# A change to a kernel

A Trainium2 kernel in raw Bass. Each change is traced through the code before it is run; then its result is given, and at the end why.

## The inputs

From the reference program:

~~~python
kernel_name = 'mk_lm_tower_d1_tok_ids2048_r4_72dcc9'
~~~

The reference program's inputs, by name, type and shape:

~~~text
x: int32 [32, 256]
L0_tok_weight: float32 [32000, 512]
L0_tok_extra: float32 [4, 512]
L0_attn_W_act: float32 [512, 1024]
L0_attn_W_val: float32 [512, 512]
L0_attn_W_rec: float32 [512, 1024]
L0_ffn_weight: float32 [512, 512]
L0_ffn_rram_variation: float32 [512, 512]
~~~

## The kernel

This version passes the check below. Parts that the changes do not touch are left out, as marked.

~~~python
from contextlib import ExitStack
import numpy as np
import concourse.bass as bass
from concourse import mybir
ALU = mybir.AluOpType
ACT = mybir.ActivationFunctionType
AX = mybir.AxisListType
F32 = mybir.dt.float32
F16 = mybir.dt.float16
I32 = mybir.dt.int32
P = 128
BATCH, SEQ, DIM, VOCAB, EXTRA = 32, 256, 512, 32000, 4
TOKENS = BATCH * SEQ
BLOCK = 512
NBLK = TOKENS // BLOCK
NSEQ = BLOCK // SEQ
TT = BLOCK // P
KT = DIM // P
PAIRS = KT // 2
SLOTS = 5
EPS = 1e-5
X_SCALE = 256.0
KV_SCALE = 2.0 ** 14
W_EXP = 13
EXP_MASK = 0x7F800000
MAGIC = 1.5 * 2.0 ** 23
TWO_PI = float(np.float32(2 * np.pi))
HALF_PI = float(np.float32(np.pi / 2))
PI_IN = 3.1415925
X_THRESHOLD, W_THRESHOLD, W_LEVEL = 0.33, 0.2, 0.6
D1, E, D3 = range(3)
ODD_FIRST = (1, 0, 3, 2)
def phase_steps():
    steps, total = np.zeros(SEQ, np.float32), 0.0
# ... lines 35 to 41 left out
def tower_kernel(nc, ids, table, w_act, w_val, w_rec, w_ffn, w_var, steps, out):
    with ExitStack() as ctx:
        def sb(name, shape, dt=F32):
            return ctx.enter_context(nc.sbuf_tensor(name, shape, dt))
        def sem(name):
            return ctx.enter_context(nc.semaphore(name))
        bank = [ctx.enter_context(nc.psum_tensor(f"bank{b}", [P, 512], F32)) for b in range(8)]
        step_row = sb("step_row", [P, SEQ])
        half = sb("half", [P, 2, TT])
        half_pi = sb("half_pi", [P, 1])
        ids_i = sb("ids_i", [P, TOKENS // P], I32)
        over = sb("over", [P, TOKENS // P], I32)
        rows = sb("rows", [P, TOKENS // P], I32)
        wact = [sb(f"wact_{n}", [P, 3, KT, DIM], F16) for n in ("hi", "lo")]
        wrec = [sb(f"wrec_{n}", [P, 3, KT, DIM], F16) for n in ("hi", "lo")]
        wval = [sb(f"wval_{n}", [P, KT, DIM], F16) for n in ("hi", "lo")]
        wffn = [sb(f"wffn_{n}", [P, KT, DIM], F16) for n in ("hi", "lo")]
# ... lines 59 to 65 left out
        z, ab, cd = [chain[:, n, :, :, :] for n in range(3)]
        kv_both = sb("kv", [P, 2, PAIRS, 2, BLOCK], F16)
        kv = [kv_both[:, n, :, :, :] for n in range(2)]
        r4 = sb("r4", [P, TT, DIM])
# ... lines 70 to 75 left out
        std = sb("std", [P, TT])
# ... lines 77 to 79 left out
        act_nat = chain[:, 0:2, :, :, :].rearrange("p n r c t -> p (n r c t)")
        act_sum = cd.rearrange("p r c t -> p (r c t)")
        rec_nat = h[:, 3:5, :, :].rearrange("p n t d -> p (n t d)")
        rec_sum = h[:, 2, :, :].rearrange("p t d -> p (t d)")
        val_nat = h[:, 3, :, :].rearrange("p t d -> p (t d)")
        var_nat = h[:, 4, :, :].rearrange("p t d -> p (t d)")
        ffn_nat = kv_both[:, :, :, :, :].rearrange("p n r c t -> p (n r c t)").bitcast(F32)
        sign = q[:, :, :].rearrange("p t d -> p (t d)")
        def two_tap(nat):
            return nat.rearrange("p (k j c) -> p k j c", k=KT, j=2)
        def by_k(flat):
            return flat.rearrange("p (k c) -> p k c", k=KT)
        ACT_W, REC_W, VAL_W, FFN_W = range(4)
        chunk_max = sb("chunk_max", [P, 2, KT])
        amax = sb("amax", [P, 4])
        amax_all = sb("amax_all", [P, 4])
        amax_pos = sb("amax_pos", [P, 4])
        pow2 = sb("pow2", [P, 4])
        wscale = sb("wscale", [P, 4])
        unscale = sb("unscale", [P, 4])
        UNSCALE = [2.0 ** -W_EXP / X_SCALE] * 2 + [2.0 ** -W_EXP / KV_SCALE, 2.0 ** -W_EXP * 0.5]
        s_ids, s_over, s_rows, s_steps = sem("s_ids"), sem("s_over"), sem("s_rows"), sem("s_steps")
        s_const, s_zero, s_marked = sem("s_constants"), sem("s_shift_zeroed"), sem("s_banks_marked")
        s_wact = [sem(f"s_wact_loaded{k}") for k in range(KT)]
        s_wrec = [sem(f"s_wrec_loaded{k}") for k in range(KT)]
        s_wval, s_wffn, s_wvar = sem("s_wval_loaded"), sem("s_wffn_loaded"), sem("s_wvar_loaded")
        s_chunk = [sem("s_act_chunk_max"), sem("s_rec_chunk_max")]
        s_amax = [sem(f"s_amax{w}") for w in range(4)]
        s_amaxall = [sem(f"s_amax_all{w}") for w in range(4)]
        s_sc = [sem(f"s_scale_steps{w}") for w in range(4)]
        s_wsum = [sem("s_act_sum"), sem("s_rec_sum")]
        s_whi = [sem(f"s_w_hi{w}") for w in range(4)]
        s_wlo = [sem(f"s_w_lo{w}") for w in range(4)]
        s_sign, s_level = sem("s_ffn_sign"), sem("s_ffn_level")
# ... lines 114 to 118 left out
        s_rstd, s_std, s_nb, s_thr = sem("s_rstd"), sem("s_std"), sem("s_nbias"), sem("s_thresholds")
# ... lines 120 to 126 left out
        s_z, s_zc, s_sq, s_sum = sem("s_z"), sem("s_z_clamped"), sem("s_z_squared"), sem("s_square_sum")
# ... lines 128 to 133 left out
        s_vps, s_t, s_h1 = sem("s_val_product"), sem("s_gated"), sem("s_h1")
# ... lines 135 to 140 left out
        LAST = NBLK - 1
        def has(j):
            return 0 <= j < NBLK
        @block.sync
        def _(sp):
            def load(nat, w, k, done):
                sp.dma_start(two_tap(nat)[:, k, :, :],
                             w.rearrange("(j k p) c -> k p j c", j=2, p=P)[k, :, :, :]).then_inc(done, 16)
            def shift(j):
                sp.wait_ge(s_xo, 2 * j + 2)
                if j > 0:
                    sp.wait_ge(s_d1, j)
                else:
                    sp.wait_ge(s_zero, 1)
                    sp.wait_ge(s_marked, 2)
                sp.dma_start(xs[1:113, :, :], xo[0:112, :, :]).then_inc(s_shift, 16)
                sp.dma_start(xs[113:128, :, :], xo[112:127, :, :]).then_inc(s_shift, 16)
            def x_transpose(j, kind, a):
                sp.wait_ge((s_hi, s_lo)[a][kind], j + 1)
                if j >= 2:
                    sp.wait_ge(s_rps, 4 * (j - 2) + 4)
                sp.dma_start_transpose(
                    xT[j % 2][a][:, kind, :, :, :].rearrange("p s k t -> p (s k) t"),
                    x16[a][:, kind, :, :].rearrange("p s c -> p (s c)")).then_inc(s_xT[kind][a], 16)
            def x_transposes(j):
                for kind in (E, D3, D1):
                    for a in range(2):
                        x_transpose(j, kind, a)
            def q_transpose(j, t):
                sp.wait_ge(s_q, 4 * j + t + 1)
                if j > 0:
                    sp.wait_ge(s_fps, 4 * (j - 1) + t + 1)
                sp.dma_start_transpose(qT[:, t, :, :], q[:, t, :]).then_inc(s_qT[t], 16)
            def store(j):
                sp.wait_ge(s_fin, 4 * j + 4)
                sp.dma_start(out_v[j, :, :, :],
                             h[:, j % SLOTS, :, :].rearrange("p (s e) d -> p s (e d)", e=2))\
                    .then_inc(s_out, 16)
            sp.dma_start(ids_i[:, :], ids[:, :]).then_inc(s_ids, 16)
            for k in range(KT):
                load(act_nat, w_act, k, s_wact[k])
            sp.dma_start(step_row[:, :], steps[:, :]).then_inc(s_steps, 16)
            shift(0)
            x_transposes(0)
            for i in range(NBLK):
                if has(i + 1):
                    shift(i + 1)
# ... lines 188 to 207 left out
        def _(pool):
            def gather(j):
                for t in range(TT):
                    pool.indirect_dma_start(
                        h[:, j % SLOTS, t, :], None, table,
                        bass.IndirectOffsetOnAxis(ap=rows[:, TT * j + t:TT * j + t + 1], axis=0),
                    ).then_inc(s_first[t] if j == 0 else s_gath[j % SLOTS], 16)
            def inverse_std(j):
                pool.wait_ge(s_ve[0], j + 1)
                pool.tensor_tensor(rstd[:, :], ve[0][:, :], half[:, 0, :], ALU.pow).then_inc(s_rstd, 1)
            def plain_std(j):
                pool.wait_ge(s_ve[1], j + 1)
                pool.tensor_tensor(std[:, :], ve[1][:, :], half[:, 1, :], ALU.pow).then_inc(s_std, 1)
            def weight_max(w):
                pool.wait_ge(s_amax[w], 1)
                pool.partition_all_reduce(amax_all[:, w:w + 1], amax[:, w:w + 1], P,
                                          bass.bass_isa.ReduceOp.max).then_inc(s_amaxall[w], 1)
            pool.memset(xs[:, :, :], 0.0).then_inc(s_zero, 1)
            pool.memset(half[:, 0, :], -0.5).then_inc(s_const, 1)
            pool.memset(half[:, 1, :], 0.5).then_inc(s_const, 1)
            pool.wait_ge(s_rows, 1)
            gather(0)
            weight_max(ACT_W)
            pool.wait_ge(s_const, 2)
            inverse_std(0)
            gather(1)
            weight_max(REC_W)
            inverse_std(1)
            for i in range(NBLK):
                if i == 0:
                    pool.wait_ge(s_wlo[REC_W], 3)
                    pool.dma_start(by_k(val_nat), w_val.rearrange("(k p) c -> p k c", p=P)).then_inc(s_wval, 16)
                    pool.dma_start(by_k(var_nat), w_var.rearrange("(k p) c -> p k c", p=P)).then_inc(s_wvar, 16)
                if i == 1:
                    pool.wait_ge(s_wlo[VAL_W], 1)
                if i == 2:
                    pool.wait_ge(s_wlo[FFN_W], 1)
                if has(i + 2):
                    if has(i - 3):
                        pool.wait_ge(s_out, 16 * (i - 2))
                    gather(i + 2)
                if i == 0:
                    weight_max(VAL_W)
                if i == 1:
                    weight_max(FFN_W)
                if has(i - 1):
                    plain_std(i - 1)
                if has(i + 2):
                    inverse_std(i + 2)
            for t in range(TT):
                pool.wait_ge(s_ve[1], LAST + t + 1)
                pool.tensor_tensor(std[:, t:t + 1], ve[1][:, t:t + 1], half[:, 1, t:t + 1], ALU.pow)\
                    .then_inc(s_std, 1)
        @block.tensor
        def _(pe):
            PARTS = ((0, 0), (0, 1), (1, 0))
            MOVING_LO_LAST = ((0, 0), (1, 0), (0, 1))
            WEIGHT_LO_LAST = ((0, 0), (0, 1), (1, 0))
# ... lines 266 to 282 left out
                                            skip_group_check=True)
                            n += 1
                return ins
            def act_product(i):
                for p in range(PAIRS):
                    if i > 0:
                        pe.wait_ge(s_rsig, 4 * (i - 1) + 2 * p + 2)
                    act_term(i, p, E, 0, 1).then_inc(s_ashare, 1)
                for p in range(PAIRS):
                    pe.wait_ge(s_acopy, 2 * i + p + 1)
                    act_term(i, p, D3, 1, 2).then_inc(s_aps, 1)
                    act_term(i, p, D1, 0, 3).then_inc(s_aps, 1)
            def rec_term(i, s, kind, e, c_first):
                n = 0
                for a, b in WEIGHT_LO_LAST:
                    if i == 0 and s == 0 and a == 0:
                        pe.wait_ge((s_whi, s_wlo)[b][REC_W], c_first)
                    for k in range(KT):
                        ins = pe.matmul(bank[4 + 2 * s + e][:, :], xT[i % 2][a][:, kind, s, k, :],
# ... lines 302 to 326 left out
            def ffn_product(j, t):
                if j == 0 and t == 0:
                    pe.wait_ge(s_whi[FFN_W], 1)
                    pe.wait_ge(s_wlo[FFN_W], 1)
                pe.wait_ge(s_qT[t], 16 * (j + 1))
                n = 0
                for k in range(KT):
                    for b in (0, 1):
                        ins = pe.matmul(bank[t][:, :], qT[:, t, k, :], wffn[b][:, k, :],
                                        start=(n == 0), stop=(n == 2 * KT - 1))
                        n += 1
                ins.then_inc(s_fps, 1)
            pe.wait_ge(s_zero, 1)
            for b in (5, 7):
                pe.matmul(bank[b][:, :], xs[:, 0, 0:P // 2].bitcast(F16), xs[:, 1, 0:DIM // 2].bitcast(F16),
                          start=True, stop=True).then_inc(s_marked, 1)
            for i in range(NBLK):
                act_product(i)
                if has(i - 1):
                    pe.wait_ge(s_kvlo, i)
                    for t in range(TT):
                        val_product(i - 1, t)
                rec_product(i)
                if has(i - 2):
                    for t in range(TT):
                        pe.wait_ge(s_t, 4 * (i - 1) + t + 1)
                        ffn_product(i - 2, t)
            for t in range(TT):
                pe.wait_ge(s_fin, 4 * (LAST - 2) + t + 1)
                pe.wait_ge(s_t, 4 * (LAST - 1) + t + 1)
                ffn_product(LAST - 1, t)
            pe.wait_ge(s_kvlo, NBLK)
            for t in range(TT):
                pe.wait_ge(s_fin, 4 * (LAST - 1) + t + 1)
# ... lines 361 to 365 left out
        def _(act):
            def load(nat, w, k, done):
                act.dma_start(two_tap(nat)[:, k, :, :],
                              w.rearrange("(j k p) c -> k p j c", j=2, p=P)[k, :, :, :]).then_inc(done, 16)
            def weight_hi(w, dst, src):
                act.activation(dst, src, ACT.Identity, scale=wscale[:, w:w + 1]).then_inc(s_whi[w], 1)
# ... lines 372 to 374 left out
            def norm_odd(j):
                act.wait_ge(s_nb, j + 1)
                if j > 0:
                    act.wait_ge(s_lo[D3], j)
                for s in range(NSEQ):
                    norm(j, 2 * s + 1, xo[:, s, :], s_xo)
            def norm_even(j):
                if j > 0:
                    act.wait_ge(s_lo[D1], j)
                for s in range(NSEQ):
                    norm(j, 2 * s, xe[:, s, :], s_xe)
            def x_hi(j, kind):
                src, ready, count = {E: (xe, s_xe, 2 * j + 2), D3: (xo, s_d3, j + 1), D1: (xe, s_d1, j + 1)}[kind]
                act.wait_ge(ready, count)
                if j > 0:
                    act.wait_ge(s_xT[kind][0], 16 * j)
                act.activation(x16[0][:, kind, :, :], src[:, :, :], ACT.Copy).then_inc(s_hi[kind], 1)
            def act_copy(i, p):
                act.wait_ge(s_ashare, 2 * i + p + 1)
                if i == 0:
                    act.wait_ge(s_marked, p + 1)
                act.activation(bank[5 + 2 * p][:, :], bank[4 + 2 * p][:, :], ACT.Copy).then_inc(s_acopy, 1)
            def rec_copy(i, s):
                act.wait_ge(s_rshare, 2 * i + s + 1)
                act.activation(bank[5 + 2 * s][:, :], bank[4 + 2 * s][:, :], ACT.Copy).then_inc(s_rcopy, 1)
            def z_sigmoid(i, n):
                p, e = n // 2, 1 - n % 2
                if i > 0 and n == 0:
                    act.wait_ge(s_kvlo, i)
                act.wait_ge(s_aps, 4 * i + n + 1)
                act.activation(z[:, p, :, :].rearrange("p c (m e) -> p c m e", e=2)[:, :, :, e],
                               bank[4 + 2 * p + e][:, :].rearrange("p (c m) -> p c m", c=2),
                               ACT.Sigmoid, scale=unscale[:, ACT_W:ACT_W + 1]).then_inc(s_z, 1)
# ... lines 408 to 413 left out
            def kv_hi(j):
                act.wait_ge(s_parts, 2 * j + 2)
                if j > 0:
                    act.wait_ge(s_vps, 4 * j)
                act.activation(kv[0].rearrange("p r c (m e q) -> p (r c m) e q", m=NSEQ, e=2),
                               z.rearrange("p r c (m q e) -> p (r c m) e q", m=NSEQ, e=2),
                               ACT.Copy).then_inc(s_kvhi, 1)
            def rec_sigmoid(i, n):
                t = ODD_FIRST[n]
                if i > 0:
                    act.wait_ge(s_h1, 4 * (i - 1) + t + 1)
                act.wait_ge(s_rps, 4 * i + n + 1)
                act.activation(r4[:, t, :], bank[4 + t][:, :], ACT.Sigmoid,
                               scale=unscale[:, REC_W:REC_W + 1]).then_inc(s_rsig, 1)
            for k in range(KT):
                act.wait_ge(s_wact[k], 16)
            for k in range(KT):
                load(rec_nat, w_rec, k, s_wrec[k])
            act.dma_start(by_k(ffn_nat), w_ffn.rearrange("(k p) c -> p k c", p=P)).then_inc(s_wffn, 16)
            act.wait_ge(s_sc[ACT_W], 4)
            act.wait_ge(s_wsum[0], KT)
            weight_hi(ACT_W, wact[0][:, E, :, :], by_k(act_sum))
            norm_odd(0)
            norm_even(0)
            x_hi(0, E)
            weight_hi(ACT_W, wact[0][:, D3, :, :], two_tap(act_nat)[:, :, 1, :])
            x_hi(0, D3)
            weight_hi(ACT_W, wact[0][:, D1, :, :], two_tap(act_nat)[:, :, 0, :])
            x_hi(0, D1)
            for i in range(NBLK):
                first = i == 0
                if has(i + 1) and not first:
                    norm_odd(i + 1)
                act_copy(i, 0)
                if has(i + 1) and not first:
                    norm_even(i + 1)
                act_copy(i, 1)
                if has(i - 1):
                    kv_hi(i - 1)
                if has(i + 1) and not first:
                    x_hi(i + 1, E)
                if has(i - 1):
                    squares(i - 1)
                if first:
                    act.wait_ge(s_sc[REC_W], 4)
                    act.wait_ge(s_wsum[1], KT)
                    weight_hi(REC_W, wrec[0][:, E, :, :], by_k(rec_sum))
                    weight_hi(REC_W, wrec[0][:, D3, :, :], two_tap(rec_nat)[:, :, 1, :])
                    weight_hi(REC_W, wrec[0][:, D1, :, :], two_tap(rec_nat)[:, :, 0, :])
                    act.wait_ge(s_wlo[ACT_W], 3)
                z_sigmoid(i, 0)
                z_sigmoid(i, 1)
                if has(i + 1) and not first:
                    x_hi(i + 1, D3)
                z_sigmoid(i, 2)
                if has(i + 1) and not first:
                    x_hi(i + 1, D1)
                z_sigmoid(i, 3)
                if first:
                    norm_odd(1)
                    norm_even(1)
                act.wait_ge(s_zc, 2 * i + 2)
                act.activation(ab, z, ACT.Square).then_inc(s_sq, 1)
                if first:
                    x_hi(1, E)
                act.preload_act_table_set("natural_log_exp_and_others")
                act.activation(cd, z, ACT.Ln).then_inc(s_lnz, 1)
                act.wait_ge(s_sum, i + 1)
                act.activation(ab[:, :, 0, :], ab[:, :, 0, :], ACT.Ln).then_inc(s_lns, 1)
                if first:
                    x_hi(1, D3)
                    x_hi(1, D1)
                rec_copy(i, 0)
                rec_copy(i, 1)
                act.wait_ge(s_mod, 4 * i + 4)
                act.activation(ab[:, :, 1, :], ab[:, :, 1, :], ACT.Exp, scale=0.5).then_inc(s_exp, 1)
                act.preload_act_table_set("sigmoid_and_others")
                act.wait_ge(s_diff, i + 1)
# ... lines 492 to 494 left out
                if first:
                    act.wait_ge(s_sc[VAL_W], 4)
                    weight_hi(VAL_W, wval[0][:, :, :], by_k(val_nat))
                if i == 1:
                    act.wait_ge(s_sc[FFN_W], 4)
                    weight_hi(FFN_W, wffn[0][:, :, :], by_k(var_nat))
                for n in range(TT):
                    rec_sigmoid(i, n)
                act.preload_act_table_set("trig_and_small")
# ... lines 504 to 513 left out
        def _(dve):
            def scans(dst, done, data0, data1, initial, op0, op1):
                for p in range(PAIRS):
                    for s in range(NSEQ):
                        cols = slice(s * SEQ, (s + 1) * SEQ)
                        dve.tensor_tensor_scan(dst[:, p, 1, cols], data0[:, p, 0, cols],
                                               step_row[:, :] if data1 is None else data1[:, p, cols],
                                               initial, op0, op1).then_inc(done, 1)
            def largest(dst, src, done):
                dve.tensor_reduce(dst, src, AX.XY if len(src.shape) == 3 else AX.X, ALU.max,
                                  apply_absolute_value=True).then_inc(done, 1)
            def weight_scale(w):
                one = slice(w, w + 1)
                dve.wait_ge(s_amaxall[w], 1)
                dve.tensor_scalar(amax_pos[:, one], amax_all[:, one], 1e-30, None, ALU.max).then_inc(s_sc[w], 1)
                dve.wait_ge(s_sc[w], 1)
                dve.tensor_scalar(pow2[:, one].bitcast(I32), amax_pos[:, one].bitcast(I32), EXP_MASK, None,
                                  ALU.bitwise_and).then_inc(s_sc[w], 1)
                dve.wait_ge(s_sc[w], 2)
                dve.tensor_scalar(wscale[:, one].bitcast(I32), pow2[:, one].bitcast(I32), -1.0,
                                  float((2 * 127 + W_EXP) << 23), ALU.mult, ALU.add).then_inc(s_sc[w], 1)
                dve.tensor_scalar(unscale[:, one], pow2[:, one], UNSCALE[w], None, ALU.mult).then_inc(s_sc[w], 1)
            def weight_lo(w, n, lo, src, hi):
                dve.wait_ge(s_sc[w], 4)
                dve.wait_ge(s_whi[w], n + 1)
                dve.scalar_tensor_tensor(lo, src, wscale[:, w:w + 1], hi, ALU.mult, ALU.subtract)\
                    .then_inc(s_wlo[w], 1)
            def two_tap_lo(w, n, dst, nat, total):
                kind = (E, D3, D1)[n]
                src = {E: by_k(total), D3: two_tap(nat)[:, :, 1, :], D1: two_tap(nat)[:, :, 0, :]}[kind]
                weight_lo(w, n, dst[1][:, kind, :, :], src, dst[0][:, kind, :, :])
            def tap_sum(w, k, nat, total):
                dve.tensor_tensor(by_k(total)[:, k, :], two_tap(nat)[:, k, 0, :], two_tap(nat)[:, k, 1, :],
                                  ALU.add).then_inc(s_wsum[w], 1)
            def norm_stats(j):
                if j > 0:
                    dve.wait_ge(s_gath[j % SLOTS], 64 * (j // SLOTS + (j % SLOTS > 0)))
                for t in range(TT):
                    if j == 0:
                        dve.wait_ge(s_first[t], 16)
                    dve.bn_stats(stats[0][:, t, :], h[:, j % SLOTS, t, :]).then_inc(s_bn[0], 1)
                for t in range(TT):
                    dve.wait_ge(s_bn[0], 4 * j + t + 1)
                    dve.bn_aggr(mv[0][:, t, :], stats[0][:, t, :]).then_inc(s_mv[0], 1)
                dve.wait_ge(s_mv[0], 4 * j + 4)
                dve.tensor_scalar(ve[0][:, :], mv[0][:, :, 1], EPS, X_SCALE ** -2, ALU.add, ALU.mult)\
                    .then_inc(s_ve[0], 1)
            def norm_bias(j):
                dve.wait_ge(s_rstd, j + 1)
                if j > 0:
                    dve.wait_ge(s_xe, 2 * j)
                dve.scalar_tensor_tensor(nbias[:, :], mv[0][:, :, 0], -1.0, rstd[:, :], ALU.mult, ALU.mult)\
                    .then_inc(s_nb, 1)
            def x_lo(j, kind):
                src = xo if kind == D3 else xe
                if kind == E:
                    dve.wait_ge(s_xe, 2 * j + 2)
                elif kind == D3:
                    dve.wait_ge(s_d3, j + 1)
                else:
                    dve.wait_ge(s_d1, j + 1)
                dve.wait_ge(s_hi[kind], j + 1)
                if j > 0:
                    dve.wait_ge(s_xT[kind][1], 16 * j)
                dve.tensor_tensor(x16[1][:, kind, :, :], src[:, :, :], x16[0][:, kind, :, :], ALU.subtract)\
                    .then_inc(s_lo[kind], 1)
            def odd_difference(j):
                dve.wait_ge(s_shift, 32 * (j + 1))
                dve.wait_ge(s_xe, 2 * j + 2)
                dve.tensor_tensor(xo[:, :, :], xo[:, :, :], xe[:, :, :], ALU.subtract).then_inc(s_d3, 1)
            def even_difference(j):
                dve.wait_ge(s_hi[E], j + 1)
                dve.tensor_tensor(xe[:, :, :], xs[:, :, :], xe[:, :, :], ALU.subtract).then_inc(s_d1, 1)
            def clamp_z(i, p):
                dve.wait_ge(s_z, 4 * i + 2 * p + 2)
                dve.tensor_scalar(z[:, p, :, :], z[:, p, :, :], 0.5, None, ALU.max).then_inc(s_zc, 1)
# ... lines 590 to 622 left out
            def gate(j, t):
                dve.wait_ge(s_r4, j + 1)
                dve.wait_ge(s_vps, 4 * j + t + 1)
                dve.scalar_tensor_tensor(r4[:, t, :], r4[:, t, :], 0.0625, bank[t][:, :], ALU.max, ALU.mult)\
                    .then_inc(s_t, 1)
            def residual(j, t):
                rows_t = h[:, j % SLOTS, t, :]
                dve.wait_ge(s_t, 4 * j + t + 1)
                dve.scalar_tensor_tensor(rows_t, r4[:, t, :], unscale[:, VAL_W:VAL_W + 1], rows_t,
                                         ALU.mult, ALU.add).then_inc(s_h1, 1)
# ... lines 633 to 662 left out
            def final(j, t):
                rows_t = h[:, j % SLOTS, t, :]
                dve.wait_ge(s_fps, 4 * j + t + 1)
                dve.scalar_tensor_tensor(rows_t, bank[t][:, :], unscale[:, FFN_W:FFN_W + 1], rows_t,
                                         ALU.mult, ALU.add).then_inc(s_fin, 1)
            dve.memset(half_pi[:, :], HALF_PI).then_inc(s_const, 1)
            dve.wait_ge(s_ids, 16)
            dve.tensor_scalar(over[:, :], ids_i[:, :], VOCAB - EXTRA, EXTRA, ALU.is_ge, ALU.mult)\
                .then_inc(s_over, 1)
            dve.wait_ge(s_over, 1)
            dve.tensor_tensor(rows[:, :], ids_i[:, :], over[:, :], ALU.add).then_inc(s_rows, 1)
            for k in range(KT):
                dve.wait_ge(s_wact[k], 16)
                largest(chunk_max[:, 0, k:k + 1], two_tap(act_nat)[:, k, :, :], s_chunk[0])
            dve.wait_ge(s_chunk[0], KT)
            largest(amax[:, ACT_W:ACT_W + 1], chunk_max[:, 0, :], s_amax[ACT_W])
            for k in range(KT):
                tap_sum(0, k, act_nat, act_sum)
            weight_scale(ACT_W)
            norm_stats(0)
            norm_bias(0)
            two_tap_lo(ACT_W, 0, wact, act_nat, act_sum)
            x_lo(0, E)
            odd_difference(0)
            even_difference(0)
            two_tap_lo(ACT_W, 1, wact, act_nat, act_sum)
            x_lo(0, D3)
            two_tap_lo(ACT_W, 2, wact, act_nat, act_sum)
            x_lo(0, D1)
            for k in range(KT):
                dve.wait_ge(s_wrec[k], 16)
                largest(chunk_max[:, 1, k:k + 1], two_tap(rec_nat)[:, k, :, :], s_chunk[1])
            dve.wait_ge(s_chunk[1], KT)
            largest(amax[:, REC_W:REC_W + 1], chunk_max[:, 1, :], s_amax[REC_W])
            for k in range(KT):
                tap_sum(1, k, rec_nat, rec_sum)
            weight_scale(REC_W)
            norm_stats(1)
            norm_bias(1)
            for i in range(NBLK):
                first = i == 0
                if first:
                    for n in range(3):
                        two_tap_lo(REC_W, n, wrec, rec_nat, rec_sum)
                if has(i - 3):
                    for t in range(TT):
                        final(i - 3, t)
# ... lines 710 to 716 left out
                    even_difference(i + 1)
                    x_lo(i + 1, D3)
                    x_lo(i + 1, D1)
                for p in range(PAIRS):
                    clamp_z(i, p)
                if first:
                    dve.wait_ge(s_wffn, 16)
                    dve.tensor_scalar(sign, ffn_nat, -W_THRESHOLD, None, ALU.is_lt).then_inc(s_sign, 1)
                    dve.wait_ge(s_sign, 1)
                    dve.scalar_tensor_tensor(sign, ffn_nat, W_THRESHOLD, sign, ALU.is_gt, ALU.subtract)\
                        .then_inc(s_sign, 1)
                dve.wait_ge(s_sq, i + 1)
                dve.tensor_tensor(ab[:, :, 0, :], ab[:, :, 0, :], ab[:, :, 1, :], ALU.add).then_inc(s_sum, 1)
                if first:
                    x_lo(1, E)
                    odd_difference(1)
                    even_difference(1)
                    x_lo(1, D3)
                    x_lo(1, D1)
                if has(i - 1):
                    gate(i - 1, 0)
                    gate(i - 1, 1)
                    residual(i - 1, 0)
                    residual(i - 1, 1)
                modulus(i)
                if first:
                    dve.wait_ge(s_wval, 16)
                    largest(amax[:, VAL_W:VAL_W + 1], val_nat, s_amax[VAL_W])
                    weight_scale(VAL_W)
                if i == 1:
                    dve.wait_ge(s_wvar, 16)
                    dve.wait_ge(s_sign, 2)
                    dve.scalar_tensor_tensor(var_nat, sign, W_LEVEL, var_nat, ALU.mult, ALU.add)\
                        .then_inc(s_level, 1)
                    dve.wait_ge(s_level, 1)
                    largest(amax[:, FFN_W:FFN_W + 1], var_nat, s_amax[FFN_W])
                    weight_scale(FFN_W)
                if has(i - 1):
                    gate(i - 1, 2)
                    gate(i - 1, 3)
# ... lines 757 to 761 left out
                if first:
                    dve.wait_ge(s_steps, 16)
                turns(i)
                if has(i - 1):
                    thresholds(i - 1)
                reduce_angle(i)
                if first:
                    weight_lo(VAL_W, 0, wval[1][:, :, :], by_k(val_nat), wval[0][:, :, :])
                if i == 1:
                    weight_lo(FFN_W, 0, wffn[1][:, :, :], by_k(var_nat), wffn[0][:, :, :])
                if has(i + 2):
                    norm_stats(i + 2)
                if i == LAST:
                    ternaries(LAST - 1)
                    for t in range(TT):
                        final(LAST - 2, t)
                parts(i)
                if has(i + 2):
                    norm_bias(i + 2)
            kv_lo(LAST)
            for t in range(TT):
                final(LAST - 1, t)
            for t in range(TT + 2):
# ... lines 785 to 805 left out
def kernel(x, L0_tok_weight, L0_tok_extra, L0_attn_W_act, L0_attn_W_val, L0_attn_W_rec, L0_ffn_weight,
           L0_ffn_rram_variation):
    import concourse.bacc as bacc
    from concourse.bass_utils import run_bass_kernel_spmd
    def by_c_tile(w, axis):
        w = np.moveaxis(np.asarray(w), axis, 0)
        w = w.reshape(PAIRS, P, 2, -1).transpose(0, 2, 1, 3).reshape(DIM, -1)
        return np.moveaxis(w, 0, axis)
    arrays = {
        "ids": np.ascontiguousarray(np.asarray(x).reshape(BATCH, P, 2).transpose(1, 0, 2).reshape(P, TOKENS // P)),
        "table": np.concatenate([np.asarray(L0_tok_weight), np.asarray(L0_tok_extra)], axis=0),
        "w_act": np.ascontiguousarray(by_c_tile(L0_attn_W_act, 0).T),
        "w_val": np.ascontiguousarray(by_c_tile(L0_attn_W_val, 1).T),
        "w_rec": np.ascontiguousarray(np.asarray(L0_attn_W_rec).T),
# ... lines 820 to 824 left out
    args = [nc.dram_tensor(name, a.shape, mybir.dt.from_np(a.dtype), kind="ExternalInput").ap()
            for name, a in arrays.items()]
    out = nc.dram_tensor("out", (BATCH, SEQ, DIM), F32, kind="ExternalOutput").ap()
# ... lines 828 to 831 left out
~~~

## The check

Each version is built for the chip and then run in the instruction-level simulator with its race detector on. The run must end, and the outputs must be finite and agree with the reference within bounds. A version can fail by a data race, a semaphore race, a deadlock, NaN or inf, wrong values, a read of memory that it has not written, or a refusal by the build. The simulator fills memory that was never written with NaN and refuses most reads of bytes that still belong to an earlier tile.

## Change 1, to the kernel above

~~~diff
--- before.py
+++ after.py
@@ -21,13 +21,14 @@
 EPS = 1e-5
 X_SCALE = 256.0
 KV_SCALE = 2.0 ** 14
-W_EXP = 13
+W_EXP = 12
 EXP_MASK = 0x7F800000
 MAGIC = 1.5 * 2.0 ** 23
 TWO_PI = float(np.float32(2 * np.pi))
 HALF_PI = float(np.float32(np.pi / 2))
 PI_IN = 3.1415925
 X_THRESHOLD, W_THRESHOLD, W_LEVEL = 0.33, 0.2, 0.6
+WARM = 20
 D1, E, D3 = range(3)
 ODD_FIRST = (1, 0, 3, 2)
 def phase_steps():
@@ -49,9 +50,8 @@
         step_row = sb("step_row", [P, SEQ])
         half = sb("half", [P, 2, TT])
         half_pi = sb("half_pi", [P, 1])
-        ids_i = sb("ids_i", [P, TOKENS // P], I32)
-        over = sb("over", [P, TOKENS // P], I32)
         rows = sb("rows", [P, TOKENS // P], I32)
+        ones = sb("ones", [P, P])
         wact = [sb(f"wact_{n}", [P, 3, KT, DIM], F16) for n in ("hi", "lo")]
         wrec = [sb(f"wrec_{n}", [P, 3, KT, DIM], F16) for n in ("hi", "lo")]
         wval = [sb(f"wval_{n}", [P, KT, DIM], F16) for n in ("hi", "lo")]
@@ -81,9 +81,9 @@
         act_sum = cd.rearrange("p r c t -> p (r c t)")
         rec_nat = h[:, 3:5, :, :].rearrange("p n t d -> p (n t d)")
         rec_sum = h[:, 2, :, :].rearrange("p t d -> p (t d)")
-        val_nat = h[:, 3, :, :].rearrange("p t d -> p (t d)")
+        val_nat = kv_both[:, :, :, :, :].rearrange("p n r c t -> p (n r c t)").bitcast(F32)
+        ffn_nat = r4[:, :, :].rearrange("p t d -> p (t d)")
         var_nat = h[:, 4, :, :].rearrange("p t d -> p (t d)")
-        ffn_nat = kv_both[:, :, :, :, :].rearrange("p n r c t -> p (n r c t)").bitcast(F32)
         sign = q[:, :, :].rearrange("p t d -> p (t d)")
         def two_tap(nat):
             return nat.rearrange("p (k j c) -> p k j c", k=KT, j=2)
@@ -92,20 +92,19 @@
         ACT_W, REC_W, VAL_W, FFN_W = range(4)
         chunk_max = sb("chunk_max", [P, 2, KT])
         amax = sb("amax", [P, 4])
-        amax_all = sb("amax_all", [P, 4])
         amax_pos = sb("amax_pos", [P, 4])
         pow2 = sb("pow2", [P, 4])
         wscale = sb("wscale", [P, 4])
         unscale = sb("unscale", [P, 4])
         UNSCALE = [2.0 ** -W_EXP / X_SCALE] * 2 + [2.0 ** -W_EXP / KV_SCALE, 2.0 ** -W_EXP * 0.5]
-        s_ids, s_over, s_rows, s_steps = sem("s_ids"), sem("s_over"), sem("s_rows"), sem("s_steps")
+        s_ids, s_ones, s_steps, s_woken = sem("s_ids"), sem("s_ones"), sem("s_steps"), sem("s_pow_woken")
         s_const, s_zero, s_marked = sem("s_constants"), sem("s_shift_zeroed"), sem("s_banks_marked")
         s_wact = [sem(f"s_wact_loaded{k}") for k in range(KT)]
         s_wrec = [sem(f"s_wrec_loaded{k}") for k in range(KT)]
         s_wval, s_wffn, s_wvar = sem("s_wval_loaded"), sem("s_wffn_loaded"), sem("s_wvar_loaded")
         s_chunk = [sem("s_act_chunk_max"), sem("s_rec_chunk_max")]
         s_amax = [sem(f"s_amax{w}") for w in range(4)]
-        s_amaxall = [sem(f"s_amax_all{w}") for w in range(4)]
+        s_bound = [sem(f"s_bound{w}") for w in range(4)]
         s_sc = [sem(f"s_scale_steps{w}") for w in range(4)]
         s_wsum = [sem("s_act_sum"), sem("s_rec_sum")]
         s_whi = [sem(f"s_w_hi{w}") for w in range(4)]
@@ -176,12 +175,16 @@
                 sp.dma_start(out_v[j, :, :, :],
                              h[:, j % SLOTS, :, :].rearrange("p (s e) d -> p s (e d)", e=2))\
                     .then_inc(s_out, 16)
-            sp.dma_start(ids_i[:, :], ids[:, :]).then_inc(s_ids, 16)
+            sp.dma_start(rows[:, :], ids[:, :]).then_inc(s_ids, 16)
             for k in range(KT):
                 load(act_nat, w_act, k, s_wact[k])
             sp.dma_start(step_row[:, :], steps[:, :]).then_inc(s_steps, 16)
+            x_transpose(0, E, 0)
+            x_transpose(0, E, 1)
             shift(0)
-            x_transposes(0)
+            for kind in (D3, D1):
+                for a in range(2):
+                    x_transpose(0, kind, a)
             for i in range(NBLK):
                 if has(i + 1):
                     shift(i + 1)
@@ -218,38 +221,30 @@
             def plain_std(j):
                 pool.wait_ge(s_ve[1], j + 1)
                 pool.tensor_tensor(std[:, :], ve[1][:, :], half[:, 1, :], ALU.pow).then_inc(s_std, 1)
-            def weight_max(w):
-                pool.wait_ge(s_amax[w], 1)
-                pool.partition_all_reduce(amax_all[:, w:w + 1], amax[:, w:w + 1], P,
-                                          bass.bass_isa.ReduceOp.max).then_inc(s_amaxall[w], 1)
             pool.memset(xs[:, :, :], 0.0).then_inc(s_zero, 1)
             pool.memset(half[:, 0, :], -0.5).then_inc(s_const, 1)
             pool.memset(half[:, 1, :], 0.5).then_inc(s_const, 1)
-            pool.wait_ge(s_rows, 1)
+            pool.wait_ge(s_const, 2)
+            pool.tensor_tensor(std[:, :], half[:, 1, :], half[:, 1, :], ALU.pow).then_inc(s_woken, 1)
+            pool.wait_ge(s_ids, 16)
             gather(0)
-            weight_max(ACT_W)
-            pool.wait_ge(s_const, 2)
+            gather(1)
             inverse_std(0)
-            gather(1)
-            weight_max(REC_W)
+            for k in range(KT):
+                pool.wait_ge(s_wrec[k], 16)
+            pool.tensor_tensor(by_k(rec_sum), two_tap(rec_nat)[:, :, 0, :], two_tap(rec_nat)[:, :, 1, :],
+                               ALU.add).then_inc(s_wsum[1], 1)
             inverse_std(1)
             for i in range(NBLK):
                 if i == 0:
                     pool.wait_ge(s_wlo[REC_W], 3)
-                    pool.dma_start(by_k(val_nat), w_val.rearrange("(k p) c -> p k c", p=P)).then_inc(s_wval, 16)
                     pool.dma_start(by_k(var_nat), w_var.rearrange("(k p) c -> p k c", p=P)).then_inc(s_wvar, 16)
-                if i == 1:
-                    pool.wait_ge(s_wlo[VAL_W], 1)
                 if i == 2:
                     pool.wait_ge(s_wlo[FFN_W], 1)
                 if has(i + 2):
                     if has(i - 3):
                         pool.wait_ge(s_out, 16 * (i - 2))
                     gather(i + 2)
-                if i == 0:
-                    weight_max(VAL_W)
-                if i == 1:
-                    weight_max(FFN_W)
                 if has(i - 1):
                     plain_std(i - 1)
                 if has(i + 2):
@@ -283,11 +278,12 @@
                                             skip_group_check=True)
                             n += 1
                 return ins
-            def act_product(i):
+            def act_shared(i):
                 for p in range(PAIRS):
                     if i > 0:
                         pe.wait_ge(s_rsig, 4 * (i - 1) + 2 * p + 2)
                     act_term(i, p, E, 0, 1).then_inc(s_ashare, 1)
+            def act_rest(i):
                 for p in range(PAIRS):
                     pe.wait_ge(s_acopy, 2 * i + p + 1)
                     act_term(i, p, D3, 1, 2).then_inc(s_aps, 1)
@@ -336,17 +332,40 @@
                                         start=(n == 0), stop=(n == 2 * KT - 1))
                         n += 1
                 ins.then_inc(s_fps, 1)
+            def bound(w):
+                pe.wait_ge(s_amax[w], 1)
+                pe.matmul(bank[w % 3][:, 0:1], ones[:, :], amax[:, w:w + 1], start=True, stop=True)\
+                    .then_inc(s_bound[w], 1)
             pe.wait_ge(s_zero, 1)
             for b in (5, 7):
                 pe.matmul(bank[b][:, :], xs[:, 0, 0:P // 2].bitcast(F16), xs[:, 1, 0:DIM // 2].bitcast(F16),
                           start=True, stop=True).then_inc(s_marked, 1)
+            pe.wait_ge(s_ones, 1)
+            bound(ACT_W)
+            pe.wait_ge(s_nb, 1)
+            for n in range(WARM):
+                pe.matmul(bank[6][:, 0:SEQ], ones[:, 0:P // 2].bitcast(F16), ones[:, :].bitcast(F16),
+                          start=True, stop=True)
             for i in range(NBLK):
-                act_product(i)
+                if i == 0:
+                    act_shared(0)
+                    bound(REC_W)
+                    act_rest(0)
+                else:
+                    act_shared(i)
+                    act_rest(i)
+                if i == 2:
+                    pe.wait_ge(s_sc[FFN_W], 4)
                 if has(i - 1):
                     pe.wait_ge(s_kvlo, i)
                     for t in range(TT):
                         val_product(i - 1, t)
+                if i == 0:
+                    bound(VAL_W)
                 rec_product(i)
+                if i == 1:
+                    pe.wait_ge(s_t, 1)
+                    bound(FFN_W)
                 if has(i - 2):
                     for t in range(TT):
                         pe.wait_ge(s_t, 4 * (i - 1) + t + 1)
@@ -415,12 +434,16 @@
                 act.wait_ge(s_parts, 2 * j + 2)
                 if j > 0:
                     act.wait_ge(s_vps, 4 * j)
+                else:
+                    act.wait_ge(s_wlo[VAL_W], 1)
                 act.activation(kv[0].rearrange("p r c (m e q) -> p (r c m) e q", m=NSEQ, e=2),
                                z.rearrange("p r c (m q e) -> p (r c m) e q", m=NSEQ, e=2),
                                ACT.Copy).then_inc(s_kvhi, 1)
             def rec_sigmoid(i, n):
                 t = ODD_FIRST[n]
-                if i > 0:
+                if i == 0:
+                    act.wait_ge(s_sign, 2)
+                else:
                     act.wait_ge(s_h1, 4 * (i - 1) + t + 1)
                 act.wait_ge(s_rps, 4 * i + n + 1)
                 act.activation(r4[:, t, :], bank[4 + t][:, :], ACT.Sigmoid,
@@ -429,25 +452,32 @@
                 act.wait_ge(s_wact[k], 16)
             for k in range(KT):
                 load(rec_nat, w_rec, k, s_wrec[k])
+            act.dma_start(by_k(val_nat), w_val.rearrange("(k p) c -> p k c", p=P)).then_inc(s_wval, 16)
             act.dma_start(by_k(ffn_nat), w_ffn.rearrange("(k p) c -> p k c", p=P)).then_inc(s_wffn, 16)
             act.wait_ge(s_sc[ACT_W], 4)
             act.wait_ge(s_wsum[0], KT)
             weight_hi(ACT_W, wact[0][:, E, :, :], by_k(act_sum))
-            norm_odd(0)
+            act.wait_ge(s_nb, 1)
             norm_even(0)
             x_hi(0, E)
+            norm_odd(0)
             weight_hi(ACT_W, wact[0][:, D3, :, :], two_tap(act_nat)[:, :, 1, :])
             x_hi(0, D3)
+            x_hi(0, D1)
+            act_copy(0, 0)
             weight_hi(ACT_W, wact[0][:, D1, :, :], two_tap(act_nat)[:, :, 0, :])
-            x_hi(0, D1)
             for i in range(NBLK):
                 first = i == 0
-                if has(i + 1) and not first:
+                if has(i + 1) and i > 1:
                     norm_odd(i + 1)
-                act_copy(i, 0)
-                if has(i + 1) and not first:
+                if not first:
+                    act_copy(i, 0)
+                if has(i + 1) and i > 1:
                     norm_even(i + 1)
                 act_copy(i, 1)
+                if i == 1:
+                    norm_odd(2)
+                    norm_even(2)
                 if has(i - 1):
                     kv_hi(i - 1)
                 if has(i + 1) and not first:
@@ -455,21 +485,23 @@
                 if has(i - 1):
                     squares(i - 1)
                 if first:
-                    act.wait_ge(s_sc[REC_W], 4)
-                    act.wait_ge(s_wsum[1], KT)
-                    weight_hi(REC_W, wrec[0][:, E, :, :], by_k(rec_sum))
-                    weight_hi(REC_W, wrec[0][:, D3, :, :], two_tap(rec_nat)[:, :, 1, :])
-                    weight_hi(REC_W, wrec[0][:, D1, :, :], two_tap(rec_nat)[:, :, 0, :])
                     act.wait_ge(s_wlo[ACT_W], 3)
                 z_sigmoid(i, 0)
                 z_sigmoid(i, 1)
+                if first:
+                    act.wait_ge(s_sc[REC_W], 4)
+                    act.wait_ge(s_wsum[1], 1)
+                    weight_hi(REC_W, wrec[0][:, E, :, :], by_k(rec_sum))
                 if has(i + 1) and not first:
                     x_hi(i + 1, D3)
                 z_sigmoid(i, 2)
+                if first:
+                    weight_hi(REC_W, wrec[0][:, D3, :, :], two_tap(rec_nat)[:, :, 1, :])
                 if has(i + 1) and not first:
                     x_hi(i + 1, D1)
                 z_sigmoid(i, 3)
                 if first:
+                    weight_hi(REC_W, wrec[0][:, D1, :, :], two_tap(rec_nat)[:, :, 0, :])
                     norm_odd(1)
                     norm_even(1)
                 act.wait_ge(s_zc, 2 * i + 2)
@@ -482,8 +514,9 @@
                 act.activation(ab[:, :, 0, :], ab[:, :, 0, :], ACT.Ln).then_inc(s_lns, 1)
                 if first:
                     x_hi(1, D3)
+                rec_copy(i, 0)
+                if first:
                     x_hi(1, D1)
-                rec_copy(i, 0)
                 rec_copy(i, 1)
                 act.wait_ge(s_mod, 4 * i + 4)
                 act.activation(ab[:, :, 1, :], ab[:, :, 1, :], ACT.Exp, scale=0.5).then_inc(s_exp, 1)
@@ -495,7 +528,7 @@
                 if first:
                     act.wait_ge(s_sc[VAL_W], 4)
                     weight_hi(VAL_W, wval[0][:, :, :], by_k(val_nat))
-                if i == 1:
+                if i == 2:
                     act.wait_ge(s_sc[FFN_W], 4)
                     weight_hi(FFN_W, wffn[0][:, :, :], by_k(var_nat))
                 for n in range(TT):
@@ -524,8 +557,8 @@
                                   apply_absolute_value=True).then_inc(done, 1)
             def weight_scale(w):
                 one = slice(w, w + 1)
-                dve.wait_ge(s_amaxall[w], 1)
-                dve.tensor_scalar(amax_pos[:, one], amax_all[:, one], 1e-30, None, ALU.max).then_inc(s_sc[w], 1)
+                dve.wait_ge(s_bound[w], 1)
+                dve.tensor_scalar(amax_pos[:, one], bank[w % 3][:, 0:1], 1e-30, None, ALU.max).then_inc(s_sc[w], 1)
                 dve.wait_ge(s_sc[w], 1)
                 dve.tensor_scalar(pow2[:, one].bitcast(I32), amax_pos[:, one].bitcast(I32), EXP_MASK, None,
                                   ALU.bitwise_and).then_inc(s_sc[w], 1)
@@ -545,6 +578,9 @@
             def tap_sum(w, k, nat, total):
                 dve.tensor_tensor(by_k(total)[:, k, :], two_tap(nat)[:, k, 0, :], two_tap(nat)[:, k, 1, :],
                                   ALU.add).then_inc(s_wsum[w], 1)
+            def rec_chunk(k):
+                dve.wait_ge(s_wrec[k], 16)
+                largest(chunk_max[:, 1, k:k + 1], two_tap(rec_nat)[:, k, :, :], s_chunk[1])
             def norm_stats(j):
                 if j > 0:
                     dve.wait_ge(s_gath[j % SLOTS], 64 * (j // SLOTS + (j % SLOTS > 0)))
@@ -666,44 +702,48 @@
                 dve.scalar_tensor_tensor(rows_t, bank[t][:, :], unscale[:, FFN_W:FFN_W + 1], rows_t,
                                          ALU.mult, ALU.add).then_inc(s_fin, 1)
             dve.memset(half_pi[:, :], HALF_PI).then_inc(s_const, 1)
-            dve.wait_ge(s_ids, 16)
-            dve.tensor_scalar(over[:, :], ids_i[:, :], VOCAB - EXTRA, EXTRA, ALU.is_ge, ALU.mult)\
-                .then_inc(s_over, 1)
-            dve.wait_ge(s_over, 1)
-            dve.tensor_tensor(rows[:, :], ids_i[:, :], over[:, :], ALU.add).then_inc(s_rows, 1)
+            dve.memset(ones[:, :], 1.0).then_inc(s_ones, 1)
             for k in range(KT):
                 dve.wait_ge(s_wact[k], 16)
                 largest(chunk_max[:, 0, k:k + 1], two_tap(act_nat)[:, k, :, :], s_chunk[0])
+                if k < KT - 1:
+                    tap_sum(0, k, act_nat, act_sum)
             dve.wait_ge(s_chunk[0], KT)
             largest(amax[:, ACT_W:ACT_W + 1], chunk_max[:, 0, :], s_amax[ACT_W])
-            for k in range(KT):
-                tap_sum(0, k, act_nat, act_sum)
+            tap_sum(0, KT - 1, act_nat, act_sum)
             weight_scale(ACT_W)
             norm_stats(0)
+            two_tap_lo(ACT_W, 0, wact, act_nat, act_sum)
             norm_bias(0)
-            two_tap_lo(ACT_W, 0, wact, act_nat, act_sum)
+            rec_chunk(0)
             x_lo(0, E)
+            two_tap_lo(ACT_W, 1, wact, act_nat, act_sum)
             odd_difference(0)
             even_difference(0)
-            two_tap_lo(ACT_W, 1, wact, act_nat, act_sum)
             x_lo(0, D3)
+            rec_chunk(1)
+            x_lo(0, D1)
             two_tap_lo(ACT_W, 2, wact, act_nat, act_sum)
-            x_lo(0, D1)
-            for k in range(KT):
-                dve.wait_ge(s_wrec[k], 16)
-                largest(chunk_max[:, 1, k:k + 1], two_tap(rec_nat)[:, k, :, :], s_chunk[1])
+            rec_chunk(2)
+            rec_chunk(3)
             dve.wait_ge(s_chunk[1], KT)
             largest(amax[:, REC_W:REC_W + 1], chunk_max[:, 1, :], s_amax[REC_W])
-            for k in range(KT):
-                tap_sum(1, k, rec_nat, rec_sum)
+            dve.wait_ge(s_wval, 16)
+            largest(amax[:, VAL_W:VAL_W + 1], val_nat, s_amax[VAL_W])
             weight_scale(REC_W)
             norm_stats(1)
             norm_bias(1)
             for i in range(NBLK):
                 first = i == 0
                 if first:
-                    for n in range(3):
-                        two_tap_lo(REC_W, n, wrec, rec_nat, rec_sum)
+                    two_tap_lo(REC_W, 0, wrec, rec_nat, rec_sum)
+                    two_tap_lo(REC_W, 1, wrec, rec_nat, rec_sum)
+                    clamp_z(0, 0)
+                    clamp_z(0, 1)
+                    two_tap_lo(REC_W, 2, wrec, rec_nat, rec_sum)
+                    x_lo(1, E)
+                    odd_difference(1)
+                    even_difference(1)
                 if has(i - 3):
                     for t in range(TT):
                         final(i - 3, t)
@@ -717,22 +757,19 @@
                     even_difference(i + 1)
                     x_lo(i + 1, D3)
                     x_lo(i + 1, D1)
-                for p in range(PAIRS):
-                    clamp_z(i, p)
-                if first:
+                if not first:
+                    for p in range(PAIRS):
+                        clamp_z(i, p)
+                dve.wait_ge(s_sq, i + 1)
+                dve.tensor_tensor(ab[:, :, 0, :], ab[:, :, 0, :], ab[:, :, 1, :], ALU.add).then_inc(s_sum, 1)
+                if first:
+                    x_lo(1, D3)
+                    x_lo(1, D1)
                     dve.wait_ge(s_wffn, 16)
                     dve.tensor_scalar(sign, ffn_nat, -W_THRESHOLD, None, ALU.is_lt).then_inc(s_sign, 1)
                     dve.wait_ge(s_sign, 1)
                     dve.scalar_tensor_tensor(sign, ffn_nat, W_THRESHOLD, sign, ALU.is_gt, ALU.subtract)\
                         .then_inc(s_sign, 1)
-                dve.wait_ge(s_sq, i + 1)
-                dve.tensor_tensor(ab[:, :, 0, :], ab[:, :, 0, :], ab[:, :, 1, :], ALU.add).then_inc(s_sum, 1)
-                if first:
-                    x_lo(1, E)
-                    odd_difference(1)
-                    even_difference(1)
-                    x_lo(1, D3)
-                    x_lo(1, D1)
                 if has(i - 1):
                     gate(i - 1, 0)
                     gate(i - 1, 1)
@@ -740,8 +777,6 @@
                     residual(i - 1, 1)
                 modulus(i)
                 if first:
-                    dve.wait_ge(s_wval, 16)
-                    largest(amax[:, VAL_W:VAL_W + 1], val_nat, s_amax[VAL_W])
                     weight_scale(VAL_W)
                 if i == 1:
                     dve.wait_ge(s_wvar, 16)
@@ -750,7 +785,6 @@
                         .then_inc(s_level, 1)
                     dve.wait_ge(s_level, 1)
                     largest(amax[:, FFN_W:FFN_W + 1], var_nat, s_amax[FFN_W])
-                    weight_scale(FFN_W)
                 if has(i - 1):
                     gate(i - 1, 2)
                     gate(i - 1, 3)
@@ -767,17 +801,21 @@
                 reduce_angle(i)
                 if first:
                     weight_lo(VAL_W, 0, wval[1][:, :, :], by_k(val_nat), wval[0][:, :, :])
-                if i == 1:
+                if i == 2:
                     weight_lo(FFN_W, 0, wffn[1][:, :, :], by_k(var_nat), wffn[0][:, :, :])
-                if has(i + 2):
+                if has(i + 2) and not first:
                     norm_stats(i + 2)
                 if i == LAST:
                     ternaries(LAST - 1)
                     for t in range(TT):
                         final(LAST - 2, t)
                 parts(i)
+                if first:
+                    norm_stats(2)
                 if has(i + 2):
                     norm_bias(i + 2)
+                if i == 1:
+                    weight_scale(FFN_W)
             kv_lo(LAST)
             for t in range(TT):
                 final(LAST - 1, t)
@@ -813,7 +851,7 @@
         return np.moveaxis(w, 0, axis)
     arrays = {
         "ids": np.ascontiguousarray(np.asarray(x).reshape(BATCH, P, 2).transpose(1, 0, 2).reshape(P, TOKENS // P)),
-        "table": np.concatenate([np.asarray(L0_tok_weight), np.asarray(L0_tok_extra)], axis=0),
+        "table": np.concatenate([np.asarray(L0_tok_weight)[:VOCAB - EXTRA], np.asarray(L0_tok_extra)], axis=0),
         "w_act": np.ascontiguousarray(by_c_tile(L0_attn_W_act, 0).T),
         "w_val": np.ascontiguousarray(by_c_tile(L0_attn_W_val, 1).T),
         "w_rec": np.ascontiguousarray(np.asarray(L0_attn_W_rec).T),
~~~

### Trace

1. Inventory, in diff order.
- `W_EXP` 13→12; `WARM = 20`.
- `ids_i`, `over` go; `ones` [128,128] F32 arrives.
- `val_nat` moves from h slot 3 to `kv_both`, `ffn_nat` from `kv_both` to `r4`.
- `amax_all`, `s_over`, `s_rows` go; `s_ones`, `s_woken`, `s_bound` arrive.
- SP: ids land in `rows`; the E transposes of block 0 precede `shift(0)`.
- Pool: the all-reduce goes, a pow writes `std`, `rec_sum` is one add, `gather(1)` is earlier, the `s_wlo[VAL_W]` wait goes.
- PE: `act_product` splits; `bound(w)` writes bank `w % 3`; warm matmuls write bank 6; a wait on `s_sc[FFN_W]` at i = 2.
- ACT: val load added; block 0 reordered; `kv_hi(0)` and `rec_sigmoid(0, n)` get waits; FFN `weight_hi` moves from i = 1 to i = 2.
- DVE: `rec_chunk`, earlier VAL maximum, block 0 reordered, FFN `weight_lo` from i = 1 to i = 2, FFN `weight_scale` to the end of i = 1.
- Host: the table keeps 31996 rows plus 4 extra.

2. Gather indices. Formerly id 31996 became row 32000, the first extra row of a 32004-row table. Now id 31996 indexes row 31996, the first extra row of 32000. `pool.wait_ge(s_ids, 16)` covers the one ids DMA. Same rows are fetched.

3. Scale. `ones.T @ amax` gives the sum of 128 non-negative maxima, at least the true maximum. The scale is 2^12 over the power of two at or below that sum, so a scaled weight stays below 2^13 and a two-tap sum below 2^14, inside fp16. `UNSCALE` uses the same `W_EXP` and `pow2`. A bound up to 128 times looser costs range, while hi plus lo keeps its relative bits except for tiny weights. No range overflow.

4. Warm matmuls. `ones[:, 0:64].bitcast(F16)` has 128 columns and `ones[:, :].bitcast(F16)` has 256, matching `bank[6][:, 0:256]`, 1 KiB of a bank. The halves of 1.0 are 0 and 1.875, finite, and `s_ones` was awaited. Nobody reads bank 6 before the product on the same engine rewrites it; the Trainium skill's tensor page says matmuls start and complete in program order.

5. Do the `bound` banks collide with a reader? ACT uses bank 0, REC 1, VAL 2, FFN 0. The first three are read in `weight_scale` before DVE reaches the later `kv_lo(0)` that PE awaits (`s_kvlo` 1) for `val_product(0, t)`. For FFN, PE waits `s_t` 1, so `gate(0, 0)` has finished with bank 0. `weight_scale(FFN_W)` reads it at the end of i = 1, and PE waits `s_sc[FFN_W]` 4 before `val_product(1, 0)`. Each rewrite is ordered.

6. Aliases. `kv_hi(0)` writes `kv[0]` over `val_nat`, but waits `s_wlo[VAL_W]` 1, after the last read of `val_nat`. `rec_sigmoid(0, n)` writes `r4` over `ffn_nat`, but waits `s_sign` 2, the second and last reader. `rec_sum` (slot 2) is finished before `gather(2)` because Pool waits `s_wlo[REC_W]` 3. DVE reads `rec_sum` only after `s_whi[REC_W]`, itself after ACT's wait on `s_wsum[1]` 1. These hold.

7. Start-up order. ACT now does `norm_even(0)`, `x_hi(0, E)`, `norm_odd(0)`; DVE's `x_lo(0, E)` needs only `s_xe` 2 and `s_hi[E]` 1, so SP's two E transposes can go before `shift(0)`. `odd_difference(0)` then waits `s_shift` 32, after ACT's `norm_odd(0)`, which needs nothing later. DVE's `two_tap_lo(ACT_W, 1)` waits `s_whi` 2, issued on ACT before `x_hi(0, D3)`. `act_copy(0, 0)` needs one shared product, which needs weights E and the E transposes only. `bound(REC_W)` follows `act_shared(0)` and `s_amax[REC_W]`, which DVE reaches after `two_tap_lo(ACT_W, 2)`; the ACT half of that comes right after `act_copy(0, 0)`. No cycle.

8. Block 0 on DVE. `two_tap_lo(REC_W, 0)` and `(REC_W, 1)` need `s_whi` 1 and 2, placed on ACT after sigmoids 1 and 2. `clamp_z(0, 1)` needs `s_z` 4, issued before the third REC hi. ACT's Square waits `s_zc` 2, then `x_hi(1, E)` releases `x_lo(1, E)`. `shift(1)` needs `s_xo` 4 and `s_d1` 1. `s_sum` 1 follows. This progresses.

9. Now the FFN weight moved by one block: who waits for `s_wlo[FFN_W]`? PE's first `ffn_product(0, 0)` is at i = 2, after `val_product(1, t)` and `rec_product(2)`, so it can wait for block 2's DVE work. The other waiter is Pool, unchanged:
`if i == 2: pool.wait_ge(s_wlo[FFN_W], 1)`, then `gather(4)`, and only afterwards `plain_std(1)`, whose increment brings `s_std` to 2.

10. What must DVE do before that `weight_lo`? At i = 2 the printed order is `turns(2)`, `thresholds(1)`, `reduce_angle(2)`, `weight_lo(FFN_W, ...)`. The removed form had `weight_lo` at i = 1 behind `thresholds(0)`, and Pool's i = 1 trip issued `plain_std(0)` behind only `s_wlo[VAL_W]`, produced at i = 0. Hence the i = 2 Pool wait was always met by block 1.

11. Does `thresholds(1)` need `plain_std(1)`? Its body is left out. The printed facts are these: `std` and `s_std` come only from Pool; `plain_std(j)` is for the ternary side (`ve[1]`), `s_thr` is declared next to `s_std`, and the final block makes one std per row tile. A threshold proportional to the deviation of block 1 must read `std` of block 1. On that reading DVE stands at `s_std` ≥ 2 while Pool stands at `s_wlo[FFN_W]` ≥ 1.

12. Could another increment free either side? `s_std` rises only in Pool's own stream; the new wake-up pow increments `s_woken`, not `s_std`, so the count before i = 2 is 1. `s_wlo[FFN_W]` rises only in the single DVE `weight_lo(FFN_W, 0, ...)`. Both streams are in order, and neither instruction can pass its wait. The cycle is closed and independent of timing.

13. Weighing. The alias moves and bank 0 reuse are closed by printed waits. The Pool–DVE cycle at block 2 depends only on `thresholds(1)` taking the std of its own block, which its name and position after `h`-side variance make nearly sure. No earlier race was found. The forecast is a hang in block 2: Pool holding `plain_std(1)` behind the FFN weight, and DVE holding the FFN weight behind the thresholds.

Verdict before the run: it deadlocks (chance of passing: 8 in 100).

### Result

The version failed with a semaphore race.

~~~text
SemaphoreRace: Pool (I-632) waits for semaphore $104 s_constants >= 2, which can be met by Pool (I-629) (incremented it to 1), DVE (I-7312) (incremented it to 2) and also by Pool (I-629) (incremented it to 1), Pool (I-630) (incremented it to 3): on hardware the wait may pass after either.
~~~

## Trying a fix

The message says that Pool's wait for `s_constants` (`s_const`) at 2 can be met by two different sets of increments. Pool I-629 and I-630 match the memsets of `half[:, 0, :]` and `half[:, 1, :]`; DVE I-7312 matches the memset of `half_pi`. I-629 plus I-7312 also reach 2, so the wake-up pow may read `half[:, 1, :]` before I-630 has written it. Before the change, Pool first waited for `s_rows`, which DVE raised after its `half_pi` memset, so that increment was ordered before the wait. The change removed `pool.wait_ge(s_rows, 1)` and set the count of 2 right behind the memsets. A repair can count all three increments or separate DVE's. Counting three leaves the shared total unchanged for any left-out waiter. No other printed wait uses `s_const`.

~~~diff
--- before.py
+++ after.py
@@ -225,5 +225,5 @@
             pool.memset(half[:, 0, :], -0.5).then_inc(s_const, 1)
             pool.memset(half[:, 1, :], 0.5).then_inc(s_const, 1)
-            pool.wait_ge(s_const, 2)
+            pool.wait_ge(s_const, 3)
             pool.tensor_tensor(std[:, :], half[:, 1, :], half[:, 1, :], ALU.pow).then_inc(s_woken, 1)
             pool.wait_ge(s_ids, 16)
~~~

Three is the total of all printed `s_const` increments, so only one set can satisfy the wait. DVE's increment comes from its first instruction and waits for nothing, so no new cycle arises. The race should go. The likely remaining fault is the hang in steps 9 to 12: Pool holds `plain_std(1)` behind `s_wlo[FFN_W]`, which DVE produces after `thresholds(1)`. If that left-out body waits for `s_std`, the version still fails, so a pass is unlikely. Chance of passing: 10 in 100.

The patched version deadlocked.

~~~text
DeadlockException: Deadlock detected!
simulate(): machine quiescent with 15 timeline(s) still parked — deadlock:
  Core 0: DVE waits for PL, PL waits for DVE.
  Core 0: DVE is stuck at I-7731 (TensorScalarPtr, kernel.py:680): s_std (Sem160) is 1 and must be >= 2. PL I-713 (TensorTensor, kernel.py:223) would add 1, but comes 8 instructions after I-701, where PL is stuck; 17 more instructions would add to
~~~

### A second try, on top of the first

The first fault is gone: the run passes the constants wait, and a second fault now shows, hidden by the race until then. DVE I-7731 needs `s_std` ≥ 2, which Pool I-713, the pow in `plain_std`, would supply eight instructions after Pool's stop at I-701. Steps 9 to 12 describe the cycle: Pool at i = 2 stands at `s_wlo[FFN_W]` ≥ 1 ahead of `plain_std(1)`, while DVE reaches the only `weight_lo(FFN_W, ...)` after `thresholds(1)`. The message is cut and names no semaphore for I-701; that wait is the likely one. The edit that moved `weight_lo` from i = 1 to i = 2 set it off. Pool must supply the deviation before that wait. `gather(4)` must still follow it, since slot 4 holds `var_nat`. Reordering Pool keeps the later FFN weight; moving `weight_lo` back would undo it.

~~~diff
--- before.py
+++ after.py
@@ -241,4 +241,5 @@
                     pool.dma_start(by_k(var_nat), w_var.rearrange("(k p) c -> p k c", p=P)).then_inc(s_wvar, 16)
                 if i == 2:
+                    plain_std(1)
                     pool.wait_ge(s_wlo[FFN_W], 1)
                 if has(i + 2):
@@ -246,5 +247,5 @@
                         pool.wait_ge(s_out, 16 * (i - 2))
                     gather(i + 2)
-                if has(i - 1):
+                if has(i - 1) and i != 2:
                     plain_std(i - 1)
                 if has(i + 2):
~~~

Pool now waits only for `s_ve[1]` ≥ 2 before raising `s_std` to 2, so DVE can reach the FFN `weight_lo`, which then admits `gather(4)`. `norm_stats(4)` comes after `weight_lo`, so it makes no new cycle. Each `plain_std` still runs once. The new risk is overwriting `std` before a left-out reader of block 0 is done; `s_ve[1]` likely rises after `thresholds(0)` in DVE's order. A further hidden race remains possible, but the printed aliases look ordered. Chance of passing: 77 in 100.

The patched version passed the check.

The run confirms the version with both mends; the hunks were not tested apart in a passing run, and the patched version was not run on a chip. Both faults are cured. The count of 3 adds a little order: Pool's pow also waits for DVE's `half_pi`, which it does not read; a separate semaphore would avoid that. The FFN move stays. That DVE's stop lies inside `thresholds(1)` rested on its left-out body. That Pool's stop at I-701 is the wait for `s_wlo[FFN_W]` was inferred too, since the message is cut. That `std` of block 0 has been read before `plain_std(1)` rewrites it also rests on left-out lines.

## Why change 1 failed

A wait for a count is safe only when one set of increments alone can reach it, as when any other increment is ordered after the wait or after the increments that it counts. Here DVE's increment was ordered after neither. Formerly `pool.wait_ge(s_rows, 1)` ordered it before the wait, so it was always among the increments counted: DVE issued the `s_rows` increment after the one for `half_pi`.

The second rule: on an in-order engine, a producer must not stand behind a wait whose increment depends on its product. With the FFN `weight_lo` at i = 1, Pool's wait at i = 2 depended on the deviation of block 0, already issued, and not on that of block 1.

On a chip the ambiguity is real, but the printed code makes it harmless. Both sets contain the increment of the memset of `half[:, 0, :]`, which `inverse_std` needs. A pow that ran too early spoils only the throwaway `std`, which `plain_std(0)` rewrites later. Not run.

The trace in hindsight. Step 1 listed "a pow writes `std`" but not the moved `pool.wait_ge(s_const, 2)`, and no later step visited it. Step 12 looked at that pow only for `s_std`. Listing each `then_inc(s_const, 1)`, three on two engines, against a wait for 2 would have shown the fault. The removed `s_rows` wait was also never traced for what it ordered. Step 13's "No earlier race was found" therefore rested on an unchecked semaphore.

The cycle of steps 9 to 12 was a separate and real fault. Step 10 was wrong that Pool formerly issued `plain_std(0)` behind only `s_wlo[VAL_W]`: `weight_max(FFN_W)` stood before it and waited for `s_amax[FFN_W]`. DVE raised that at i = 1 before `thresholds(0)`, so there was still no cycle. Step 11 inferred the `s_std` wait from names, so step 12's "The cycle is closed" claimed more than the printed lines showed. The run after the first try bore it out, with `s_std` at 1 and 2 needed. In the patched version Pool issues `plain_std(1)` before it waits for the FFN weight, and the hang is gone.

To carry over. When a wait moves or an earlier wait on its engine is removed, list every increment of its semaphore across engines. Check that only one set of them can reach the awaited count, and that the set includes the writer of what the next instruction reads. When a producer moves later, check what its waiters hold back behind them.
